# Router weights loaded as rows and transposed on the tensor engine through PSUM, with the high part of the output weights moved to GpSimd

A Trainium2 kernel in raw Bass, reviewed for correctness before it was run.

## The reference

~~~python
import numpy as np
import jax
import jax.numpy as jnp
def _softmax(x, axis=-1):
    return jax.nn.softmax(x, axis=axis)
def _gelu(x):
    return jax.nn.gelu(x, approximate=True)
def _silu(x):
    return jax.nn.silu(x)
def _sigmoid(x):
    return jax.nn.sigmoid(x)
def _layernorm(x, axis=-1, eps=1e-05):
    m = jnp.mean(x, axis=axis, keepdims=True)
    v = jnp.var(x, axis=axis, keepdims=True)
    return (x - m) / jnp.sqrt(v + eps)
def _scatter_add(tgt, idx, src, axis=0):
    return tgt.at[idx].add(src)
def _segment_sum(src, seg, n):
    return jax.ops.segment_sum(src, seg, n)
kernel_name = 'mk_prb_d1_jaxref_r2_206248'
def setup_inputs(seed: int=0):
    np.random.seed(seed)
    _w = jnp.asarray
    def _L0_attn_setup():
        import jax, jax.numpy as jnp
        import numpy as np
        B, L, E, H = (4, 2048, 512, 16)
        D = E // H
        EPS = 0.0001
        key = jax.random.key(seed)
        k1, k2, k3 = jax.random.split(key, 3)
        x = jax.random.normal(k1, (B, L, E), dtype=jnp.float32)
        W_qkv = jax.random.normal(k2, (E, 3 * E), dtype=jnp.float32) * (1.0 / np.sqrt(E))
        b_qkv = jnp.zeros((3 * E,), dtype=jnp.float32)
        W_out = jax.random.normal(k3, (E, E), dtype=jnp.float32) * (1.0 / np.sqrt(E))
        b_out = jnp.zeros((E,), dtype=jnp.float32)
        return {'x': x, 'W_qkv': W_qkv, 'b_qkv': b_qkv, 'W_out': W_out, 'b_out': b_out}
    _L0_attn_in = _L0_attn_setup()
    def _L0_ffn_setup():
        import jax, jax.numpy as jnp
        import numpy as np
        N_EXPERT_CAPACITY = 2
        key = jax.random.key(seed)
        k1, k2, k3, k4 = jax.random.split(key, 4)
        B, S, D, E, F = (8, 512, 512, 8, 1024)
        x = jax.random.normal(k1, (B, S, D), dtype=jnp.float32)
        choice_w = jax.random.uniform(k2, (E, D), dtype=jnp.float32, minval=-1.0, maxval=1.0) * (1.0 / np.sqrt(D))
        w1 = jax.random.uniform(k3, (E, D, F), dtype=jnp.float32, minval=-1.0, maxval=1.0) * (1.0 / np.sqrt(D))
        w2 = jax.random.uniform(k4, (E, F, D), dtype=jnp.float32, minval=-1.0, maxval=1.0) * (1.0 / np.sqrt(F))
        return {'x': x, 'choice_w': choice_w, 'w1': w1, 'w2': w2}
    _L0_ffn_in = _L0_ffn_setup()
    _d = {'L0_attn_x': _L0_attn_in['x'], 'L0_attn_W_qkv': _L0_attn_in['W_qkv'], 'L0_attn_b_qkv': _L0_attn_in['b_qkv'], 'L0_attn_W_out': _L0_attn_in['W_out'], 'L0_attn_b_out': _L0_attn_in['b_out'], 'L0_ffn_choice_w': _L0_ffn_in['choice_w'], 'L0_ffn_w1': _L0_ffn_in['w1'], 'L0_ffn_w2': _L0_ffn_in['w2']}
    _x0 = _d['L0_attn_x']
    _d['L0_attn_x'] = jax.random.normal(jax.random.fold_in(jax.random.key(seed), 1), (2, 4096, 512), dtype=_x0.dtype)
    del _x0
    return _d
def reference(L0_attn_x, L0_attn_W_qkv, L0_attn_b_qkv, L0_attn_W_out, L0_attn_b_out, L0_ffn_choice_w, L0_ffn_w1, L0_ffn_w2):
    def _L0_attn_ref(x, W_qkv, b_qkv, W_out, b_out):
        import jax, jax.numpy as jnp
        import numpy as np
        B, L, E, H = (4, 2048, 512, 16)
        D = E // H
        EPS = 0.0001
        Bb, Ll, Ee = x.shape
        qkv = x @ W_qkv + b_qkv
        q, k, v = jnp.split(qkv, 3, axis=-1)
        q = q.reshape(Bb, Ll, H, D).transpose(0, 2, 1, 3)
        k = k.reshape(Bb, Ll, H, D).transpose(0, 2, 1, 3)
        v = v.reshape(Bb, Ll, H, D).transpose(0, 2, 1, 3)
        positions = jnp.arange(Ll, dtype=jnp.float32).reshape(1, 1, Ll, 1)
        cos_w = jnp.cos(jnp.pi / 2 * positions / Ll)
        sin_w = jnp.sin(jnp.pi / 2 * positions / Ll)
        q_prime = jax.nn.relu(q)
        k_prime = jax.nn.relu(k)
        q_cos, q_sin = (q_prime * cos_w, q_prime * sin_w)
        k_cos, k_sin = (k_prime * cos_w, k_prime * sin_w)
        kv_cos = jnp.einsum('bhld,bhle->bhde', k_cos, v)
        kv_sin = jnp.einsum('bhld,bhle->bhde', k_sin, v)
        context = jnp.einsum('bhld,bhde->bhle', q_cos, kv_cos) + jnp.einsum('bhld,bhde->bhle', q_sin, kv_sin)
        k_cos_sum = k_cos.sum(axis=2)
        k_sin_sum = k_sin.sum(axis=2)
        norm = jnp.einsum('bhld,bhd->bhl', q_cos, k_cos_sum) + jnp.einsum('bhld,bhd->bhl', q_sin, k_sin_sum)
        output = context / (norm[..., None] + EPS)
        output = output.transpose(0, 2, 1, 3).reshape(Bb, Ll, Ee)
        return output @ W_out + b_out
    def _L0_ffn_ref(x, choice_w, w1, w2):
        import jax, jax.numpy as jnp
        import numpy as np
        N_EXPERT_CAPACITY = 2
        B, S, D = x.shape
        E = choice_w.shape[0]
        k = S * N_EXPERT_CAPACITY // E
        probs = jax.nn.softmax(jnp.einsum('bsd,ed->bse', x, choice_w), axis=-1)
        G, I = jax.lax.top_k(jnp.swapaxes(probs, -1, -2), k)
        x_in = jnp.take_along_axis(x[:, None, :, :], I[..., None], axis=2)
        h = jax.nn.silu(jnp.einsum('bekd,edf->bekf', x_in, w1))
        x_mlp = jnp.einsum('bekf,efd->bekd', h, w2)
        b_idx = jnp.arange(B)[:, None, None]
        out = jnp.zeros_like(x).at[b_idx, I].add(G[..., None] * x_mlp)
        return out
    x = L0_attn_x
    xn = _layernorm(x, axis=-1)
    x = x + _L0_attn_ref(xn, L0_attn_W_qkv, L0_attn_b_qkv, L0_attn_W_out, L0_attn_b_out) + _L0_ffn_ref(xn, L0_ffn_choice_w, L0_ffn_w1, L0_ffn_w2)
    return x
_drawn_inputs = setup_inputs
def setup_inputs(seed=0):
    import zlib
    import numpy as np
    out = dict(_drawn_inputs(seed))
    spreads = {'L0_attn_b_qkv': (0.0, 0.1), 'L0_attn_b_out': (0.0, 0.1)}
    factors = {}
    for name, (base, spread) in spreads.items():
        noise = np.random.default_rng([zlib.crc32(name.encode()), seed]).standard_normal(out[name].shape)
        drawn = base * np.exp(spread * noise) if base else spread * noise
        out[name] = jnp.asarray(drawn.astype(out[name].dtype))
    for name, factor in factors.items():
        out[name] = (out[name] * factor).astype(out[name].dtype)
    return out
~~~

## The kernel before

This version passed the check below.

Parts that the change does not touch are left out, as marked.

~~~python
from contextlib import ExitStack
import numpy as np
import concourse.bass as bass
from concourse import mybir
ALU = mybir.AluOpType
ACT = mybir.ActivationFunctionType
AX = mybir.AxisListType
F32 = mybir.dt.float32
F32R = mybir.dt.float32r
BF16 = mybir.dt.bfloat16
I32 = mybir.dt.int32
P = 128
B, L, D = 2, 4096, 512
H, HD = 16, 32
E, F = 8, 1024
CAP = L * 2 // E
KD = D // P
G = KD
HPG = P // HD
KF = F // P
BLK = 512
TPB = BLK // P
NBLK = L // BLK
NT = L // P
ROW = D + E
LN_EPS = 1e-5
NORM_EPS = 1e-4
UNITS = B * CAP // BLK
HALVES = CAP // BLK
SLOT_TILES = CAP // P
BITS = 30
VW = P + 2
CON_LOADS = 4 + KD
HALF = D // 2
Q, K, V, O = range(4)
AHEAD, DMA_AHEAD = 1, 16
ROUTE = BITS + 4
C_IDENT, C_BLOCK, C_LOWER, C_IOTA, C_COS, C_SIN, C_EIGHT, C_TILE, C_PCOL, C_HEAD, C_END = np.cumsum(
    [0, P, P, P, P, NT, NT, 8, NT, 1, HPG]).tolist()
def constants():
    p = np.arange(P)
    c = np.zeros((P, C_END), np.float32)
    same = p[:, None] // NT == p[None, :] // NT
    c[:, C_IDENT:C_BLOCK] = np.eye(P)
    c[:, C_BLOCK:C_LOWER] = same
    c[:, C_LOWER:C_IOTA] = same & (p[:, None] < p[None, :])
    c[:, C_IOTA:C_COS] = p[None, :]
    angle = (np.float32(np.pi / 2) * np.arange(L, dtype=np.float32) / np.float32(L)).reshape(NT, P).T
    c[:, C_COS:C_SIN] = np.cos(angle)
    c[:, C_SIN:C_EIGHT] = np.sin(angle)
    c[:, C_EIGHT:C_TILE] = np.arange(8)
    c[:, C_TILE:C_PCOL] = np.arange(NT)
    c[:, C_PCOL] = p
    c[:, C_HEAD:C_END] = p[:, None] // HD == np.arange(HPG)[None, :]
    bits = np.zeros((P, NT), np.int32)
    bits[:, :BITS] = 1 << np.arange(BITS - 1, -1, -1)
    return c, bits
class Steps:
# ... lines 59 to 72 left out
def build(nc, x, w_qkv, b_qkv, w_out, b_out, choice_w, w1, w2, consts, bits, out, scratch):
    xf = x.rearrange("b l d -> (b l) d")
    of = out.rearrange("b l d -> (b l) d")
    with ExitStack() as ctx:
        def sem(name):
            return ctx.enter_context(nc.semaphore(name))
        def keep(name, shape, dt=F32):
            return ctx.enter_context(nc.sbuf_tensor(name, shape, dt))
        ps = ctx.enter_context(nc.psum_tensor("ps", [P, 8, 512], F32))
# ... lines 82 to 86 left out
        zero = keep("zero", [P, 2 * VW], BF16)
        ident = con[:, C_IDENT:C_BLOCK]
        same_block = con[:, C_BLOCK:C_LOWER]
        earlier = con[:, C_LOWER:C_IOTA]
        with ExitStack() as early:
            def sb(name, shape, dt=F32):
                return early.enter_context(nc.sbuf_tensor(name, shape, dt))
            wq_hi = sb("wq_hi", [P, KD, 3 * D + E], F32R)
            wq_lo = sb("wq_lo", [P, KD, 3 * D + E], F32R)
            qT = sb("qT", [P, G, L])
            wo_hi = sb("wo_hi", [P, KD, D], F32R)
            wo_lo = sb("wo_lo", [P, KD, D], F32R)
            xT_hi = sb("xT_hi", [P, KD, BLK], F32R)
            xT_lo = sb("xT_lo", [P, KD, BLK], F32R)
            xq = sb("xq", [P, 2, D])
            xn = sb("xn", [P, TPB, D])
            k_hi = sb("k_hi", [P, 2, D], F32R)
            k_lo = sb("k_lo", [P, 2, D], F32R)
            vv_hi = sb("vv_hi", [P, 2, G, 2, 132], F32R)
            vv_lo = sb("vv_lo", [P, 2, G, 2, 132], F32R)
            work = sb("work", [P, 2, G, 132])
            xo = sb("xo", [P, 2, D])
            bk = sb("bk", [P, D])
            bv = sb("bv", [P, D])
            bo = sb("bo", [P, D])
            bq = sb("bq", [P, KD])
            ch = sb("ch", [P, KD, E])
            logit = sb("logit", [P, NT, E])
            prob = sb("prob", [P, NT, E])
            probE = sb("probE", [P, E, NT])
            probT = sb("probT", [P, 2, P])
            mark = sb("mark", [P, 2, P])
            stats = sb("stats", [P, 2, 6])
            mv = sb("mv", [P, 2, 2])
            var1 = sb("var1", [P, 2])
            std = sb("std", [P, 2])
            rstd = sb("rstd", [P, 2])
            newt = sb("newt", [P, 2])
            rden = sb("rden", [P, G, HPG])
            top = sb("top", [P, NT])
            thr = sb("thr", [P, 2], I32)
            cand = sb("cand", [P, 2], I32)
            hit = sb("hit", [P, 2], I32)
            cnt = sb("cnt", [P, 4])
            pre = sb("pre", [P, 4])
        kf = work[:, 0, :, :].rearrange("p g c -> p (g c)")[:, 0:D]
        vf = work[:, 1, :, :]
        sum_hi, sum_lo = vv_hi[:, 0, :, :, :], vv_lo[:, 0, :, :, :]
        def raw_weights(part):
            return qT[:, part, L // 2:].rearrange("p (k d) -> p k d", k=KD)
        def q_part(pair, par):
            return pair[:, 1, :, :, :].rearrange("p g t c -> p (g t c)")[:, par * D:(par + 1) * D].rearrange(
                "p (g c) -> p g c", g=G)
        with ExitStack() as late:
            def sb(name, shape, dt=F32):
                return late.enter_context(nc.sbuf_tensor(name, shape, dt))
            w1_raw = sb("w1_raw", [P, KD, F])
            w2_raw = sb("w2_raw", [P, KF, D])
            w1_hi = sb("w1_hi", [P, KD, F], F32R)
            w1_lo = sb("w1_lo", [P, KD, F], F32R)
            w2_hi = sb("w2_hi", [P, KF, D], F32R)
            w2_lo = sb("w2_lo", [P, KF, D], F32R)
            rows = sb("rows", [P, 2, TPB, ROW])
            xi_hi = sb("xi_hi", [P, KD, BLK], F32R)
            xi_lo = sb("xi_lo", [P, KD, BLK], F32R)
            h_hi = sb("h_hi", [P, KF, BLK], F32R)
            h_lo = sb("h_lo", [P, KF, BLK], F32R)
            hf = sb("hf", [P, 2, BLK])
            y = sb("y", [P, TPB, D])
            one_lo = sb("one_lo", [P, 2, 8, P], BF16)
            one_hi = sb("one_hi", [P, NT, 8], BF16)
            pay = sb("pay", [P, NT, 16], BF16)
            idx_f = sb("idx_f", [P, 8])
            idx_next = sb("idx_next", [P, B * SLOT_TILES], I32)
            idx = sb("idx", [P, B * SLOT_TILES], I32)
        table_in, con_in = sem("table_in"), sem("con_in")
        w_in = [sem(f"w{part}_in") for part in "qkvo"]
        x_in, xn_ready = sem("x_in"), sem("xn_ready")
        xn_stored = [sem(f"xn_stored{s}") for s in range(2)]
        dve_steps = sem("dve_steps")
        wo_ready = sem("wo_ready")
        w_ready, w_hi_ready = sem("w_ready"), sem("w_hi_ready")
        var_ready, std_ready = sem("var_ready"), sem("std_ready")
        tr_done, xT_hi_ready, xT_ready = sem("tr_done"), sem("xT_hi_ready"), sem("xT_ready")
        mm_done, lg_read = sem("mm_done"), sem("lg_read")
        k_read, v_read = sem("k_read"), sem("v_read")
        q_read = sem("q_read")
        k_hi_ready, k_ready, vv_ready = sem("k_hi_ready"), sem("k_ready"), sem("vv_ready")
        kv_zero, kv_done = sem("kv_zero"), sem("kv_done")
        sums_ready = sem("sums_ready")
        q_hi_ready, q_ready, ctx_done = sem("q_hi_ready"), sem("q_ready"), sem("ctx_done")
        sin_ready, o_raw, o_ready = sem("sin_ready"), sem("o_raw"), sem("o_ready")
        otr_done, oT_hi_ready, oT_ready = sem("otr_done"), sem("oT_hi_ready"), sem("oT_ready")
        out_done, res_ready, fin = sem("out_done"), sem("res_ready"), sem("fin")
        xo_in = [sem(f"xo_in{s}") for s in range(2)]
        out_stored = [sem(f"out_stored{s}") for s in range(2)]
        soft_sub, soft_exp, prob_ready, prob_stored = sem("soft_sub"), sem("soft_exp"), sem("prob_ready"), sem("prob_stored")
        route_dve, route_pe = sem("route_dve"), sem("route_pe")
        rank_out = sem("rank_out")
        w1_in, w2_in = sem("w1_in"), sem("w2_in")
        w1_hi_ready, w1_ready, w2_hi_ready, w2_ready = sem("w1_hi_ready"), sem("w1_ready"), sem("w2_hi_ready"), sem("w2_ready")
        rows_in = [sem(f"rows_in{s}") for s in range(2)]
        list_dve, list_pe, idx_ready, idx_copied = sem("list_dve"), sem("list_pe"), sem("idx_ready"), sem("idx_copied")
        gtr_done, xi_hi_ready, xi_ready = sem("gtr_done"), sem("xi_hi_ready"), sem("xi_ready")
        up_done, silu_done, h_ready = sem("up_done"), sem("silu_done"), sem("h_ready")
        down_done, y_ready = sem("down_done"), sem("y_ready")
# ... lines 193 to 198 left out
        def stage2_steps(eng, step):
            for t in range(2):
                step(t, t % 2)
            with eng.Fori(0, (NT - 4) // 2) as j:
                for s in range(2):
                    step(j * 2 + (2 + s), s)
            for t in range(NT - 2, NT + 2):
                step(t, t % 2)
        @block.sync
        def _(sp):
            for signal in (mm_done, kv_done, vv_ready, q_read, k_read, v_read, lg_read, o_raw, otr_done, out_done, fin, list_pe, idx_ready,
                           silu_done, h_ready, down_done, y_ready, expert_added):
                sp.sem_inc(signal, AHEAD)
            for signal in (prob_stored, *out_stored):
                sp.sem_inc(signal, DMA_AHEAD)
            def store_normed(j, s):
                sp.wait_ge(xn_ready, j * TPB + (2 * s + 2))
                sp.dma_start(scratch[bass.ds(j * BLK + 2 * s * P, 2 * P), 0:D].rearrange("(t p) d -> p t d", p=P),
                             xn[:, 2 * s:2 * s + 2, :]).then_inc(xn_stored[s], 16)
            def load_x(row):
                sp.dma_start(xq[:, :, :], xf[bass.ds(row, 2 * P), :].rearrange("(t p) d -> p t d", p=P)
                             ).then_inc(x_in, 16)
            def load_weights(part):
                src = w_out if part == O else w_qkv[:, part * D:(part + 1) * D]
                sp.dma_start(raw_weights(part), src.rearrange("(k p) d -> p k d", p=P)).then_inc(w_in[part], 16)
            load_x(0)
            sp.dma_start(xo[:, :, :], xf[2 * P:4 * P, :].rearrange("(t p) d -> p t d", p=P)).then_inc(x_in, 16)
            sp.dma_start(con[:, :], consts).then_inc(table_in, 16)
            sp.dma_start(bit[:, :], bits).then_inc(table_in, 16)
            load_weights(Q)
            load_weights(V)
            with nc.allow_non_contiguous_dma("small transposed loads"):
                sp.dma_start(bq[:, :], b_qkv[0:D].rearrange("(m p) -> p m", p=P)).then_inc(con_in, 16)
                for k in range(KD):
                    sp.dma_start(ch[:, k, :], choice_w[:, k * P:(k + 1) * P].rearrange("e p -> p e")
                                 ).then_inc(con_in, 16)
            for n, dst in ((1, bk), (2, bv)):
                sp.dma_start(dst[:, :], b_qkv[n * D:(n + 1) * D].rearrange("(a d) -> a d", a=1).to_broadcast([P, D])
                             ).then_inc(con_in, 16)
            sp.dma_start(bo[:, :], b_out.rearrange("(a d) -> a d", a=1).to_broadcast([P, D])).then_inc(con_in, 16)
            load_weights(K)
            load_weights(O)
            store_normed(0, 0)
            store_normed(0, 1)
            def load_w1(e):
                sp.dma_start(w1_raw[:, :, :], w1[bass.ds(e, 1), :, :].rearrange("e (k p) f -> p (e k) f", p=P)
                             ).then_inc(w1_in, 16)
            def load_w2(e):
                sp.dma_start(w2_raw[:, :, :], w2[bass.ds(e, 1), :, :].rearrange("e (k p) d -> p (e k) d", p=P)
                             ).then_inc(w2_in, 16)
            for b in range(B):
                with sp.Fori(0, NBLK) as i:
                    nxt = b * NBLK + i + 1
                    src = (nxt % (B * NBLK)) * BLK
                    for s in range(2):
                        sp.wait_ge(xn_ready, nxt * TPB + 2 * s)
                        load_x(src + 2 * s * P)
                        sp.wait_ge(xn_ready, nxt * TPB + (2 * s + 2))
                        sp.dma_start(scratch[bass.ds(src + 2 * s * P, 2 * P), 0:D].rearrange("(t p) d -> p t d", p=P),
                                     xn[:, 2 * s:2 * s + 2, :]).then_inc(xn_stored[s], 16)
                if b == B - 1:
# ... lines 260 to 270 left out
                def store_out(t, par):
                    sp.wait_ge(fin, AHEAD + b * NT + t + 1)
                    sp.dma_start(of[bass.ds(b * L + t * P, P), :], xo[:, par, :]).then_inc(out_stored[par], 16)
                with sp.Fori(0, NT // 2 - 1) as j:
                    for par in range(2):
                        store_out(j * 2 + par, par)
                        sp.wait_ge(out_stored[par], DMA_AHEAD + (b * (NT // 2) + j + 1) * 16)
                        load_res(j * 2 + (2 + par), par)
                for par in range(2):
                    store_out(NT - 2 + par, par)
            with sp.Fori(0, E) as e:
                nxt_e = (e + 1) % E
                sp.wait_ge(w1_ready, (e + 1) * KF)
                load_w1(nxt_e)
                sp.wait_ge(w2_ready, (e + 1) * KF)
                load_w2(nxt_e)
            sp.wait_ge(w1_in, 16 * (E + 1))
            sp.wait_ge(w2_in, 16 * (E + 1))
            for s in range(2):
                sp.wait_ge(xn_stored[s], 16 * (B * NBLK + 1))
                sp.wait_ge(out_stored[s], DMA_AHEAD + 16 * B * NT // 2)
            sp.wait_ge(prob_stored, DMA_AHEAD + 16 * B)
            for b in range(B):
                sp.wait_ge(added[b], 16 * E * SLOT_TILES)
        @block.gpsimd
        def _(pool):
            pool.wait_ge(w_hi_ready, 4)
            nc.gpsimd.tensor_tensor(wo_lo[:, :, :], raw_weights(O), wo_hi[:, :, :].bitcast(F32), ALU.subtract
                                    ).then_inc(wo_ready, 1)
            pool.wait_ge(con_in, CON_LOADS * 16)
            with pool.Fori(0, B) as b:
                with pool.Fori(0, NT // 2) as j:
                    for par in range(2):
                        n = b * NT + j * 2 + par
                        pool.wait_ge(xo_in[par], (b * (NT // 2) + j + 1) * 16)
                        nc.gpsimd.tensor_tensor(xo[:, par, :], xo[:, par, :], bo[:, :], ALU.add).then_inc(res_ready, 1)
            def gather(table, col, buf, tt):
                nc.gpsimd.indirect_dma_start(rows[:, buf, tt, :], None, scratch[:, :],
                                             bass.IndirectOffsetOnAxis(ap=table[:, col:col + 1], axis=0)
                                             ).then_inc(rows_in[buf], 16)
            def copy_list(b):
                cols = slice(b * SLOT_TILES, (b + 1) * SLOT_TILES)
                nc.gpsimd.tensor_copy(idx[:, cols], idx_next[:, cols]).then_inc(idx_copied, 1)
            for s in range(2):
                pool.wait_ge(xn_stored[s], 16 * (B * NBLK + 1))
                pool.wait_ge(out_stored[s], DMA_AHEAD + 16 * B * NT // 2)
            pool.wait_ge(prob_stored, DMA_AHEAD + 16 * B)
            pool.wait_ge(idx_ready, AHEAD + 1)
            copy_list(0)
            for tt in range(TPB):
                gather(idx_next, tt, 0, tt)
            with pool.Fori(0, E) as e:
                for u in range(UNITS):
                    b = u // HALVES
                    pool.wait_ge(y_ready, AHEAD + e * (UNITS * TPB) + u * TPB)
                    if u % HALVES == 0:
                        pool.wait_ge(idx_copied, e * B + (b + 1))
                    if u == 1:
                        pool.wait_ge(idx_ready, AHEAD + e * B + 2)
                        apart(pool)
                        copy_list(1)
                    elif u == UNITS - 1:
                        pool.wait_ge(idx_ready, AHEAD + e * B + 3)
                        pool.wait_ge(added[0], (e + 1) * (16 * SLOT_TILES))
                        apart(pool)
                        copy_list(0)
                    apart(pool)
                    for tt in range(TPB):
                        col = ((u + 1) % UNITS) * TPB + tt
                        gather(idx_next, col, (u + 1) % 2, tt)
                    for tt in range(TPB):
                        pool.wait_ge(y_ready, AHEAD + e * (UNITS * TPB) + (u * TPB + tt + 1))
                        apart(pool)
                        nc.gpsimd.indirect_dma_start(
                            of[:, :], bass.IndirectOffsetOnAxis(ap=idx[:, u * TPB + tt:u * TPB + tt + 1], axis=0),
                            y[:, tt, :], None, compute_op=ALU.add).then_inc(added[b], 16)
                pool.wait_ge(added[B - 1], (e + 1) * (16 * SLOT_TILES))
                pool.sem_inc(expert_added, 1)
            pool.wait_ge(rows_in[0], 64 * (E * UNITS // 2 + 1))
        @block.scalar
        def _(act):
            def sqrt(j, s):
                act.wait_ge(var_ready, j * 2 + s + 1)
                nc.scalar.activation(std[:, :], var1[:, :], ACT.Sqrt).then_inc(std_ready, 1)
            def turned_hi(j, t, matmuls, bank=7):
                act.wait_ge(tr_done, j * TPB + t + 1)
                if matmuls is not None:
                    act.wait_ge(mm_done, AHEAD + matmuls)
                nc.scalar.copy(xT_hi[:, :, t * P:(t + 1) * P],
                               ps[:, bank, :].rearrange("p (k c) -> p k c", k=KD)).then_inc(xT_hi_ready, 1)
            sqrt(0, 0)
            sqrt(0, 1)
            for part in (Q, V, K):
                act.wait_ge(w_in[part], 16)
                if part == V:
                    act.wait_ge(con_in, CON_LOADS * 16)
                    nc.scalar.copy(wq_hi[:, :, 3 * D:3 * D + E], ch[:, :, :])
                nc.scalar.copy(wq_hi[:, :, part * D:(part + 1) * D], raw_weights(part)).then_inc(w_hi_ready, 1)
                if part == Q:
                    for t in range(TPB):
                        turned_hi(0, t, None, 4 + t)
            act.wait_ge(w_in[O], 16)
            nc.scalar.copy(wo_hi[:, :, :], raw_weights(O)).then_inc(w_hi_ready, 1)
            with act.Fori(0, B) as b:
                with act.Fori(0, NBLK) as i:
                    n = b * NBLK + i
                    def q_out(m):
                        act.wait_ge(mm_done, AHEAD + n * 12 + (m + 1))
                        nc.scalar.activation(qT[:, m, bass.ds(i * BLK, BLK)], ps[:, (5, 6, 5, 4)[m], :], ACT.Relu,
                                             bias=bq[:, m:m + 1]).then_inc(q_read, 1)
                    sqrt(n + 1, 0)
                    q_out(0)
                    q_out(1)
                    q_out(2)
                    sqrt(n + 1, 1)
                    q_out(3)
                    for t in range(TPB):
                        turned_hi(n + 1, t, n * 12 + (2 * t + 6))
                        act.wait_ge(k_read, AHEAD + n * TPB + t + 1)
                        act.wait_ge(kv_done, AHEAD + n * TPB + max(t - 1, 0))
                        nc.scalar.activation(k_hi[:, t % 2, :], kf, ACT.Relu).then_inc(k_hi_ready, 1)
                def q_hi(t, par):
                    if first(t, 2):
                        act.wait_ge(ctx_done, b * NT + t - 1)
                    nc.scalar.copy(q_part(vv_hi, par), qT[:, :, bass.ds(t * P, P)]).then_inc(q_hi_ready, 1)
                act.wait_ge(soft_sub, b + 1)
                nc.scalar.activation(logit[:, :, :], logit[:, :, :], ACT.Exp).then_inc(soft_exp, 1)
                act.wait_ge(kv_done, AHEAD + (b + 1) * NT)
                q_hi(0, 0)
                def step(t, par):
# ... lines 401 to 407 left out
                    if first(t, 1) and not (isinstance(t, int) and t > NT):
                        act.wait_ge(otr_done, AHEAD + b * NT + t)
                        if first(t, 3):
                            act.wait_ge(out_done, AHEAD + b * NT + t - 2)
                        nc.scalar.copy(k_hi[:, 1 - par, :], ps[:, 6, :]).then_inc(oT_hi_ready, 1)
                stage2_steps(act, step)
            def w1_high(e, m):
                sl = slice(m * P, (m + 1) * P)
                nc.scalar.copy(w1_hi[:, :, sl], w1_raw[:, :, sl]).then_inc(w1_hi_ready, 1)
            def rows_hi(unit, tt):
                act.wait_ge(gtr_done, unit * TPB + tt + 1)
                nc.scalar.copy(xi_hi[:, :, tt * P:(tt + 1) * P],
                               ps[:, 6 + tt % 2, :].rearrange("p (k c) -> p k c", k=KD)).then_inc(xi_hi_ready, 1)
            act.wait_ge(w1_in, 16)
            for m in range(KF):
                w1_high(0, m)
            for tt in range(TPB):
                rows_hi(0, tt)
            with act.Fori(0, E) as e:
                for u in range(UNITS):
                    n = e * UNITS + u
                    for m in range(KF):
# ... lines 430 to 432 left out
                        if u == 0:
                            if m == 0:
                                act.wait_ge(w2_in, (e + 1) * 16)
                                act.wait_ge(down_done, AHEAD + n * TPB)
                            nc.scalar.copy(w2_hi[:, m, :], w2_raw[:, m, :]).then_inc(w2_hi_ready, 1)
                    if u == 0:
                        act.wait_ge(expert_added, AHEAD + e)
# ... lines 440 to 455 left out
        def _(dve):
            me = Steps(dve, dve_steps)
            def norm_half(j, s, src, loads, reuse):
                dve.wait_ge(x_in, loads * 16)
                for tt in range(2):
                    me.did(nc.vector.bn_stats(stats[:, tt, :], src[:, tt, :]))
# ... lines 462 to 472 left out
                me.did(nc.vector.tensor_tensor(newt[:, :], newt[:, :], var1[:, :], ALU.mult))
                me.wait()
                me.did(nc.vector.tensor_scalar(newt[:, :], newt[:, :], -0.5, 1.5, ALU.mult, ALU.add))
                me.wait()
                me.did(nc.vector.tensor_tensor(rstd[:, :], rstd[:, :], newt[:, :], ALU.mult))
                me.wait()
                if reuse:
                    dve.wait_ge(xn_stored[s], j * 16)
                    dve.wait_ge(tr_done, j * TPB - 2 + 2 * s)
                for tt in range(2):
                    nc.vector.tensor_scalar(xn[:, 2 * s + tt, :], src[:, tt, :], mv[:, tt, 0:1], rstd[:, tt:tt + 1],
                                            ALU.subtract, ALU.mult).then_inc(xn_ready, 1)
            def turned_lo(j, t, bank=7):
                dve.wait_ge(xT_hi_ready, j * TPB + t + 1)
                sl = slice(t * P, (t + 1) * P)
                nc.vector.tensor_tensor(xT_lo[:, :, sl], ps[:, bank, :].rearrange("p (k c) -> p k c", k=KD),
                                        xT_hi[:, :, sl].bitcast(F32), ALU.subtract).then_inc(xT_ready, 1)
            norm_half(0, 0, xq, 2, False)
            norm_half(0, 1, xo, 2, False)
            dve.wait_ge(table_in, 2 * 16)
            nc.vector.tensor_copy(iota_bf[:, :], con[:, C_IOTA:C_COS])
            nc.vector.memset(zero[:, :], 0.0)
            for step, part in enumerate((Q, V, K)):
                dve.wait_ge(w_hi_ready, step + 1)
                if part == V:
                    nc.vector.tensor_tensor(wq_lo[:, :, 3 * D:3 * D + E], ch[:, :, :],
                                            wq_hi[:, :, 3 * D:3 * D + E].bitcast(F32), ALU.subtract)
                if part == K:
                    nc.vector.memset(rank_lo[:, :, E:E + 1, :], -1.0)
                    nc.vector.memset(rank_hi[:, :, E:E + 1, :], -1.0)
                hi, lo = (a[:, :, part * D:(part + 1) * D] for a in (wq_hi, wq_lo))
                nc.vector.tensor_tensor(lo[:, :, :], raw_weights(part), hi[:, :, :].bitcast(F32), ALU.subtract
                                        ).then_inc(w_ready, 1)
                if part == Q:
                    for t in range(TPB):
                        turned_lo(0, t, 4 + t)
            N_BLOCK, N_PAIR, N_BATCH, N_EXPERT = 2 * 9 + 2 * TPB, 10, 389, 40
            with dve.Fori(0, B) as b:
                me.enter(b, N_BATCH)
                me.did(nc.vector.memset(vf[:, :, P:P + 1], 1.0))
                me.did(nc.vector.memset(vf[:, :, P + 1:VW], 0.0))
                me.wait()
                apart(dve)
                with dve.Fori(0, NBLK) as i:
                    me.enter(i, N_BLOCK)
                    n = b * NBLK + i
                    for s in range(2):
                        norm_half(n + 1, s, xq, n * 2 + (s + 3), True)
                    for t in range(TPB):
                        par = t % 2
                        dve.wait_ge(mm_done, AHEAD + n * 12 + (2 * t + 5))
# ... lines 524 to 540 left out
                        dve.wait_ge(mm_done, AHEAD + n * 12 + (2 * t + 6))
                        nc.vector.tensor_tensor(kf, ps[:, 4, :], bk[:, :], ALU.add).then_inc(k_read, 1)
                        turned_lo(n + 1, t)
                        dve.wait_ge(k_hi_ready, n * TPB + t + 1)
                        nc.vector.scalar_tensor_tensor(k_lo[:, par, :], kf, 0.0, k_hi[:, par, :].bitcast(F32),
                                                       ALU.max, ALU.subtract).then_inc(k_ready, 1)
                    me.leave(NBLK)
# ... lines 548 to 696 left out
                def dve_steps2():
                    for t in range(2):
                        step(t, t % 2)
                    with dve.Fori(0, (NT - 4) // 2) as j:
                        me.enter(j, N_PAIR)
                        for s in range(2):
# ... lines 703 to 758 left out
            for m in range(2, KF):
                w1_low(m, m + 1)
            with dve.Fori(0, E) as e:
                me.enter(e, N_EXPERT)
                for u in range(UNITS):
# ... lines 764 to 786 left out
                                w1_low(m, e * KF + (KF + m + 1))
                    if made:
                        list_tail(of_b, turn, e * B + 1)
                me.leave(E)
        @block.tensor
        def _(pe):
            def product(dst, lhs, rhs, start, stop):
                (a_hi, a_lo), (b_hi, b_lo) = lhs, rhs
                nc.tensor.matmul(dst, a_hi, b_hi, start=start, stop=False, skip_group_check=True)
                nc.tensor.matmul(dst, a_hi, b_lo, start=False, stop=False, skip_group_check=True)
                return nc.tensor.matmul(dst, a_lo, b_hi, start=False, stop=stop, skip_group_check=True)
            def pair(ab, *where):
                return tuple(a[where] for a in ab)
            xT, wq, wo = (xT_hi, xT_lo), (wq_hi, wq_lo), (wo_hi, wo_lo)
            al = slice(None)
            def turn_x(j, t, bank=7):
                pe.wait_ge(xn_ready, j * TPB + (t + 1))
                if bank == 7 and not isinstance(j, int):
                    pe.wait_ge(xT_ready, j * TPB + t)
                for k in range(KD):
                    last = nc.tensor.transpose(ps[:, bank, k * P:(k + 1) * P], xn[:, t, k * P:(k + 1) * P], ident)
                last.then_inc(tr_done, 1)
            pe.wait_ge(table_in, 2 * 16)
            for t in range(TPB):
                turn_x(0, t, 4 + t)
            pe.wait_ge(w_ready, 1)
            pe.wait_ge(xT_ready, TPB)
            with pe.Fori(0, B) as b:
                for g in range(G):
                    nc.tensor.matmul(ps[:, g, 0:2 * VW], iota_bf[:, :], zero[:, :], start=True, stop=False,
                                     skip_group_check=True)
                def q_first(half):
                    cols = slice(half * HALF, (half + 1) * HALF)
                    for k in range(KD):
                        last = product(ps[:, 5, cols], pair(wq, al, k, slice(0, P)), pair(xT, al, k, cols),
                                       k == 0, k == KD - 1)
                    if half == 1:
                        last.then_inc(mm_done, 1)
                q_first(0)
                with pe.Fori(0, NBLK) as i:
                    n = b * NBLK + i
                    def kv(t):
                        par = t % 2
                        pe.wait_ge(k_ready, n * TPB + t + 1)
                        pe.wait_ge(vv_ready, AHEAD + n * TPB + t + 1)
                        for g in range(G):
                            cols = slice(g * P, (g + 1) * P)
                            last = product(ps[:, g, 0:2 * VW].rearrange("p (a c) -> p a c", a=2),
                                           pair((k_hi, k_lo), al, par, cols),
                                           pair((vv_hi, vv_lo), al, par, g, al, slice(0, VW)), False, False)
                        last.then_inc(kv_done, 1)
# ... lines 838 to 850 left out
                    for t in range(TPB):
# ... lines 852 to 865 left out
                        if t == 0:
                            pe.wait_ge(w_ready, 3)
                            pe.wait_ge(wo_ready, 1)
                            pe.wait_ge(q_read, AHEAD + n * KD + 4)
                        else:
# ... lines 871 to 885 left out
                def step(t, par):
# ... lines 887 to 894 left out
                    if first(t, 1) and not (isinstance(t, int) and t > NT):
# ... lines 896 to 898 left out
                        for g in range(G):
                            last = nc.tensor.transpose(ps[:, 6, g * P:(g + 1) * P], work[:, 1, g, 0:P], ident)
                        last.then_inc(otr_done, 1)
                    if isinstance(t, int) and t == NT:
                        exchange(BITS + 1)
                        nc.tensor.matmul(ps[:, 7, 0:4], same_block, cnt[:, 0:4], start=True, stop=True)
                        nc.tensor.matmul(ps[:, 7, 4:6], earlier, cnt[:, 2:4], start=True, stop=True
                                         ).then_inc(route_pe, 1)
                    if isinstance(t, int) and t == NT + 1:
                        exchange(BITS + 2)
                        nc.tensor.matmul(ps[:, 7, 0:2], earlier, cnt[:, 0:2], start=True, stop=True
                                         ).then_inc(route_pe, 1)
                    if first(t, 2):
# ... lines 912 to 917 left out
                    if isinstance(t, int) and t == 1:
                        exchange(0)
                        for h in range(2):
                            last = nc.tensor.transpose(
                                ps[:, 7, h * P:(h + 1) * P],
                                probE[:, 4 * h:4 * h + 4, :].rearrange("p e t -> p (e t)"), ident)
                        last.then_inc(route_pe, 1)
                    if first(t, 1) and not (isinstance(t, int) and t > BITS):
                        exchange(t)
                        nc.tensor.matmul(ps[:, 7, 0:2], same_block, cnt[:, 0:2], start=True, stop=True
                                         ).then_inc(route_pe, 1)
                pe.wait_ge(sums_ready, b + 1)
                stage2_steps(pe, step)
                exchange(BITS + 3)
                for h in range(2):
                    last = nc.tensor.transpose(ps[:, 7, h * P:(h + 1) * P], mark[:, h, :], ident)
                last.then_inc(route_pe, 1)
                pe.wait_ge(fin, AHEAD + (b + 1) * NT)
                pe.wait_ge(rank_out, b + 1)
            def make_list(turn, c):
# ... lines 938 to 940 left out
                for j in range(8):
                    last = nc.tensor.matmul(ps[:, 4, 0:16], one_lo[:, c % 2, j, :], pay[:, c * 8 + j, :],
                                            start=(c == 0 and j == 0), stop=(c == 3 and j == 7),
                                            skip_group_check=True)
                last.then_inc(list_pe, 1)
            def turn_rows(buf, loaded, before, tt):
# ... lines 947 to 949 left out
                for k in range(KD):
                    last = nc.tensor.transpose(ps[:, 6 + tt % 2, k * P:(k + 1) * P],
                                               rows[:, buf, tt, k * P:(k + 1) * P], ident)
                last.then_inc(gtr_done, 1)
            for c in range(4):
# ... lines 955 to 957 left out
            xi, w1s, w2s, hs = (xi_hi, xi_lo), (w1_hi, w1_lo), (w2_hi, w2_lo), (h_hi, h_lo)
            with pe.Fori(0, E) as e:
                for u in range(UNITS):
                    n = e * UNITS + u
# ... lines 962 to 983 left out
_INS = ['L0_attn_x', 'L0_attn_W_qkv', 'L0_attn_b_qkv', 'L0_attn_W_out', 'L0_attn_b_out', 'L0_ffn_choice_w',
        'L0_ffn_w1', 'L0_ffn_w2']
def kernel(**inputs):
# ... lines 987 to 991 left out
    for name, a in [(n, np.ascontiguousarray(inputs[n])) for n in _INS] + [("consts", table), ("bits", bits)]:
        arrays[f"in_{name}_dram"] = a
        args.append(nc.dram_tensor(f"in_{name}_dram", a.shape, mybir.dt.from_np(a.dtype), kind="ExternalInput").ap())
    args.append(nc.dram_tensor("out_0_dram", (B, L, D), F32, kind="ExternalOutput").ap())
    args.append(nc.dram_tensor("normed_rows", (B * L, ROW), F32, kind="Internal").ap())
# ... lines 997 to 1000 left out
~~~

## The change

The change replaces four transposed loads of `choice_w`, which read single elements, with one contiguous load of its eight rows into the idle `kf` area. The tensor engine turns these rows into the unused last 32 columns of PSUM bank 3, and ScalarE and VectorE split them from there into `wq_hi` and `wq_lo`. The rounding of `wo_hi` moves from ScalarE to GpSimd. ScalarE now waits for the bias loads only just before the main loop, so start-up waits on fewer slow loads.

~~~diff
--- before.py
+++ after.py
@@ -29,9 +29,9 @@
 HALVES = CAP // BLK
 SLOT_TILES = CAP // P
 BITS = 30
 VW = P + 2
-CON_LOADS = 4 + KD
+CON_LOADS = 4
 HALF = D // 2
 Q, K, V, O = range(4)
 AHEAD, DMA_AHEAD = 1, 16
 ROUTE = BITS + 4
@@ -109,9 +109,8 @@
             bk = sb("bk", [P, D])
             bv = sb("bv", [P, D])
             bo = sb("bo", [P, D])
             bq = sb("bq", [P, KD])
-            ch = sb("ch", [P, KD, E])
             logit = sb("logit", [P, NT, E])
             prob = sb("prob", [P, NT, E])
             probE = sb("probE", [P, E, NT])
             probT = sb("probT", [P, 2, P])
@@ -130,8 +129,10 @@
             cnt = sb("cnt", [P, 4])
             pre = sb("pre", [P, 4])
         kf = work[:, 0, :, :].rearrange("p g c -> p (g c)")[:, 0:D]
         vf = work[:, 1, :, :]
+        ch_rows = kf[0:E, :]
+        ch = ps[:, 3, 512 - KD * E:].rearrange("p (k e) -> p k e", k=KD)
         sum_hi, sum_lo = vv_hi[:, 0, :, :, :], vv_lo[:, 0, :, :, :]
         def raw_weights(part):
             return qT[:, part, L // 2:].rearrange("p (k d) -> p k d", k=KD)
         def q_part(pair, par):
@@ -159,13 +160,14 @@
             idx_f = sb("idx_f", [P, 8])
             idx_next = sb("idx_next", [P, B * SLOT_TILES], I32)
             idx = sb("idx", [P, B * SLOT_TILES], I32)
         table_in, con_in = sem("table_in"), sem("con_in")
+        ch_in, ch_turned = sem("ch_in"), sem("ch_turned")
         w_in = [sem(f"w{part}_in") for part in "qkvo"]
         x_in, xn_ready = sem("x_in"), sem("xn_ready")
         xn_stored = [sem(f"xn_stored{s}") for s in range(2)]
         dve_steps = sem("dve_steps")
-        wo_ready = sem("wo_ready")
+        wo_ready, wo_hi_ready = sem("wo_ready"), sem("wo_hi_ready")
         w_ready, w_hi_ready = sem("w_ready"), sem("w_hi_ready")
         var_ready, std_ready = sem("var_ready"), sem("std_ready")
         tr_done, xT_hi_ready, xT_ready = sem("tr_done"), sem("xT_hi_ready"), sem("xT_ready")
         mm_done, lg_read = sem("mm_done"), sem("lg_read")
@@ -225,14 +227,12 @@
             sp.dma_start(xo[:, :, :], xf[2 * P:4 * P, :].rearrange("(t p) d -> p t d", p=P)).then_inc(x_in, 16)
             sp.dma_start(con[:, :], consts).then_inc(table_in, 16)
             sp.dma_start(bit[:, :], bits).then_inc(table_in, 16)
             load_weights(Q)
+            sp.dma_start(ch_rows, choice_w[:, :]).then_inc(ch_in, 16)
             load_weights(V)
-            with nc.allow_non_contiguous_dma("small transposed loads"):
+            with nc.allow_non_contiguous_dma("small transposed load"):
                 sp.dma_start(bq[:, :], b_qkv[0:D].rearrange("(m p) -> p m", p=P)).then_inc(con_in, 16)
-                for k in range(KD):
-                    sp.dma_start(ch[:, k, :], choice_w[:, k * P:(k + 1) * P].rearrange("e p -> p e")
-                                 ).then_inc(con_in, 16)
             for n, dst in ((1, bk), (2, bv)):
                 sp.dma_start(dst[:, :], b_qkv[n * D:(n + 1) * D].rearrange("(a d) -> a d", a=1).to_broadcast([P, D])
                              ).then_inc(con_in, 16)
             sp.dma_start(bo[:, :], b_out.rearrange("(a d) -> a d", a=1).to_broadcast([P, D])).then_inc(con_in, 16)
@@ -293,9 +293,11 @@
             for b in range(B):
                 sp.wait_ge(added[b], 16 * E * SLOT_TILES)
         @block.gpsimd
         def _(pool):
-            pool.wait_ge(w_hi_ready, 4)
+            pool.wait_ge(w_in[O], 16)
+            nc.gpsimd.tensor_copy(wo_hi[:, :, :], raw_weights(O)).then_inc(wo_hi_ready, 1)
+            pool.wait_ge(wo_hi_ready, 1)
             nc.gpsimd.tensor_tensor(wo_lo[:, :, :], raw_weights(O), wo_hi[:, :, :].bitcast(F32), ALU.subtract
                                     ).then_inc(wo_ready, 1)
             pool.wait_ge(con_in, CON_LOADS * 16)
             with pool.Fori(0, B) as b:
@@ -362,16 +364,15 @@
             sqrt(0, 1)
             for part in (Q, V, K):
                 act.wait_ge(w_in[part], 16)
                 if part == V:
-                    act.wait_ge(con_in, CON_LOADS * 16)
-                    nc.scalar.copy(wq_hi[:, :, 3 * D:3 * D + E], ch[:, :, :])
+                    act.wait_ge(ch_turned, 1)
+                    nc.scalar.copy(wq_hi[:, :, 3 * D:3 * D + E], ch)
                 nc.scalar.copy(wq_hi[:, :, part * D:(part + 1) * D], raw_weights(part)).then_inc(w_hi_ready, 1)
                 if part == Q:
                     for t in range(TPB):
                         turned_hi(0, t, None, 4 + t)
-            act.wait_ge(w_in[O], 16)
-            nc.scalar.copy(wo_hi[:, :, :], raw_weights(O)).then_inc(w_hi_ready, 1)
+            act.wait_ge(con_in, CON_LOADS * 16)
             with act.Fori(0, B) as b:
                 with act.Fori(0, NBLK) as i:
                     n = b * NBLK + i
                     def q_out(m):
@@ -494,9 +495,9 @@
             nc.vector.memset(zero[:, :], 0.0)
             for step, part in enumerate((Q, V, K)):
                 dve.wait_ge(w_hi_ready, step + 1)
                 if part == V:
-                    nc.vector.tensor_tensor(wq_lo[:, :, 3 * D:3 * D + E], ch[:, :, :],
+                    nc.vector.tensor_tensor(wq_lo[:, :, 3 * D:3 * D + E], ch,
                                             wq_hi[:, :, 3 * D:3 * D + E].bitcast(F32), ALU.subtract)
                 if part == K:
                     nc.vector.memset(rank_lo[:, :, E:E + 1, :], -1.0)
                     nc.vector.memset(rank_hi[:, :, E:E + 1, :], -1.0)
@@ -808,8 +809,13 @@
                 last.then_inc(tr_done, 1)
             pe.wait_ge(table_in, 2 * 16)
             for t in range(TPB):
                 turn_x(0, t, 4 + t)
+                if t == 1:
+                    pe.wait_ge(ch_in, 16)
+                    for k in range(KD):
+                        last = nc.tensor.transpose(ch[:, k, :], ch_rows[:, k * P:(k + 1) * P], ident[0:E, 0:E])
+                    last.then_inc(ch_turned, 1)
             pe.wait_ge(w_ready, 1)
             pe.wait_ge(xT_ready, TPB)
             with pe.Fori(0, B) as b:
                 for g in range(G):
~~~

## The check

The check is the build for the chip, then a run in the instruction-level simulator with its race detector on. The run must end, and the outputs must be finite and agree with the reference within bounds. The ways it can end:

A. it passes
B. a data race: two accesses to the same memory (SBUF, PSUM or DRAM) that nothing orders, a PSUM bank conflict among them
C. a semaphore race: a wait that different increments can meet, or an increment or clear that is not ordered with a wait and can change what the wait sees
D. deadlock or hang: instructions wait on each other for ever, whether the build finds the cycle, the simulator stops, or the run times out
E. NaN or inf turns up in an output or on the way
F. wrong values: finite, but they differ from the reference by more than the check allows
G. a read of memory that was never written or still holds another tile's data, or an access out of bounds
H. the build refuses the kernel: no space, an operand or instruction that the hardware rules do not allow, or a check of the builder such as low-precision accumulation
I. the chip stops the program with an error

## The review, before the run

**PSUM bank 3, the new home of `ch`.** `ch = ps[:, 3, 512 - KD * E:]` is columns 480 to 511. It has one writer and two readers:
- PE writes it after `turn_x(0, 1, 5)` and signals `ch_turned`.
- ScalarE reads it after `act.wait_ge(ch_turned, 1)`, in part V.
- VectorE reads it after `dve.wait_ge(w_hi_ready, step + 1)` with step 1, which orders it behind ScalarE.

These three are ordered among themselves.

The next PE access to the bank is the clearing matmul `nc.tensor.matmul(ps[:, g, 0:2 * VW], iota_bf[:, :], zero[:, :], start=True, ...)`. At g = 3 it writes columns 0 to 259 of bank 3 on all partitions. Right before it PE waits only for `w_ready` 1 and `xT_ready` 4.
- `w_ready` reaches 1 after VectorE's part Q subtraction.
- `xT_ready` reaches 4 after `turned_lo(0, 3, 7)`, still part Q.
- That depends on ScalarE only up to `turned_hi(0, 3, None, 7)`.

ScalarE's `nc.scalar.copy(wq_hi[:, :, 3 * D:3 * D + E], ch)` comes after that copy. VectorE's read comes later still, before `w_ready` reaches 2. Nothing therefore orders the clearing matmul against either read.

The columns do not meet (0–259 against 480–511), so the values survive, and `start=True` clears bits rather than data. But the Trainium skill's PSUM page says collisions go by bank and 32-partition quadrant, disjoint columns included, and asks for semaphores per bank. In likely timing ScalarE's read falls before the matmul and VectorE's after it. A detector that goes by ordering still sees an unordered pair. The old `ch` was in SBUF, so waiting for `w_ready` 1 used to be enough. This is the place that deserves the least trust.

**`kf` as landing area.** The load fills partitions 0–7, 512 columns, and PE reads them after `ch_in` 16. VectorE first overwrites `kf` after `mm_done` for a K product, which PE issues later. Safe. `vf` is the other half of `work`.

**Transpose shapes.** The input is [8, 128], the identity [8, 8] and the output [128, 8], all fp32. Four outputs fill 32 columns. Safe.

**`con_in`.** Four loads remain (bq, bk, bv, bo), and `CON_LOADS = 4` matches. ScalarE waits for 64 before any `q_out`, so `bq` is ordered. The K product at t = 0 waits for `q_read` at `AHEAD + n * KD + 4`, so `bk` follows the biases. Reuse of bank 5 by the third Q product needs the first `q_out`, which should cover `bv`; that wait is in lines not shown and is not changed.

**`wo_hi` and `wo_lo`.** GpSimd waits for `w_in[O]`, copies, waits for its own `wo_hi_ready`, subtracts and signals `wo_ready`. The self-wait covers the GpSimd-to-GpSimd dependency. PE's `pe.wait_ge(wo_ready, 1)` at t = 0 covers both outputs. ScalarE overwrites `raw_weights(O)` from block 4 on, after `mm_done` values behind that wait. Safe.

**`w_hi_ready`.** It now ends at 3. VectorE waits for 1, 2 and 3, and the GpSimd wait for 4 is gone. No wait is stranded in the code shown.

**Deadlock.** The `ch_rows` load has no wait in front of it, and `turn_x(0, 2)` depends on nothing behind `ch_turned`. The new order closes no cycle.

**Space and aliasing.** Removing `ch` saves 128 bytes per partition. The early tensors after it lie near byte 199,568 of the shared region, and the late tensors end near 182,200. No new overlap arises.

**Numerics and reads.** The transpose with an identity passes fp32 values through, and the split into high and low parts is the same. `wo_hi` is still written as F32R. All 32 columns of `ch` are written before they are read.

Chances: A 26%, B 64%, C 1%, D 2%, E 1%, F 2%, G 1%, H 2%, I 1%.

Forecast: B

## The result

The version failed with a data race.

~~~text
PsumBankConflict: PSUM bank conflict (core 0): PE WRITE(ps) and the earlier Activation READ(ps) both use PSUM bank 3, partitions 0-31, and nothing orders them: the earlier instruction is Activation instruction #8 and engine PE is only synchronized with Activation instructions through #7. Two engines may not access one 2048-byte PSUM bank within the same 32-partition quadrant at the same time, reads included and whether or not their bytes overlap (here partitions 0-127 on Activation and 0-127 on PE): the bank is one single-ported RAM per partition and the hardware does not arbitrate. On trn2 the NEFF runs to completion and NRT reports TRAINIUM_NC_ERROR_TYPE_PSUM_COLLISION (NRT_EXEC_COMPLETED_WITH_ERR, code 1004), a colliding read can return corrupted data and a colliding Activation or DVE write is mostly dropped; measured for every pairing of a PE write, an Activation read or write and a DVE read or write in one block, clean across quadrants and across banks. Order the two with a semaphore wait, or put them on different banks. (neuron-cc's scheduler fences such pairs, in a pass concourse does not run; Tile serializes the accesses to each PSUM bank.)
Prior Instruction I-624 : ACT TensorCopy wait:S[ch_turned]>=1 out=[dt.float32r@wq_hi_set+1536:[[6176, 128], [1544, 4], [1, 8]]] in=[dt.float32@ps_set+2016:[[4096, 128], [1, 32]]] 
Current Instruction I-2746 :  PE Matmult out=[dt.float32@ps_set+1536:[[4096, 128], [1, 260]]] in=[dt.bfloat16@zero_set:[[260, 128], [1, 260]], dt.bfloat16@iota_bf_set:[[128, 128], [1, 128]]] start_tensor_calc=True stop_tensor_calc=False tile_size=(128, 128) tile_position=(0, 0) 
~~~

## The repair

A later version passed the same check. Against the failing version:

~~~diff
--- before.py
+++ after.py
@@ -155,19 +155,19 @@
             hf = sb("hf", [P, 2, BLK])
             y = sb("y", [P, TPB, D])
             one_lo = sb("one_lo", [P, 2, 8, P], BF16)
             one_hi = sb("one_hi", [P, NT, 8], BF16)
             pay = sb("pay", [P, NT, 16], BF16)
             idx_f = sb("idx_f", [P, 8])
             idx_next = sb("idx_next", [P, B * SLOT_TILES], I32)
             idx = sb("idx", [P, B * SLOT_TILES], I32)
         table_in, con_in = sem("table_in"), sem("con_in")
-        ch_in, ch_turned = sem("ch_in"), sem("ch_turned")
+        ch_in, ch_turned, ch_hi_ready = sem("ch_in"), sem("ch_turned"), sem("ch_hi_ready")
         w_in = [sem(f"w{part}_in") for part in "qkvo"]
         x_in, xn_ready = sem("x_in"), sem("xn_ready")
         xn_stored = [sem(f"xn_stored{s}") for s in range(2)]
         dve_steps = sem("dve_steps")
         wo_ready, wo_hi_ready = sem("wo_ready"), sem("wo_hi_ready")
         w_ready, w_hi_ready = sem("w_ready"), sem("w_hi_ready")
         var_ready, std_ready = sem("var_ready"), sem("std_ready")
         tr_done, xT_hi_ready, xT_ready = sem("tr_done"), sem("xT_hi_ready"), sem("xT_ready")
         mm_done, lg_read = sem("mm_done"), sem("lg_read")
@@ -358,25 +358,25 @@
                 act.wait_ge(tr_done, j * TPB + t + 1)
                 if matmuls is not None:
                     act.wait_ge(mm_done, AHEAD + matmuls)
                 nc.scalar.copy(xT_hi[:, :, t * P:(t + 1) * P],
                                ps[:, bank, :].rearrange("p (k c) -> p k c", k=KD)).then_inc(xT_hi_ready, 1)
             sqrt(0, 0)
             sqrt(0, 1)
             for part in (Q, V, K):
                 act.wait_ge(w_in[part], 16)
-                if part == V:
-                    act.wait_ge(ch_turned, 1)
-                    nc.scalar.copy(wq_hi[:, :, 3 * D:3 * D + E], ch)
                 nc.scalar.copy(wq_hi[:, :, part * D:(part + 1) * D], raw_weights(part)).then_inc(w_hi_ready, 1)
                 if part == Q:
                     for t in range(TPB):
                         turned_hi(0, t, None, 4 + t)
+                        if t == 1:
+                            act.wait_ge(ch_turned, 1)
+                            nc.scalar.copy(wq_hi[:, :, 3 * D:3 * D + E], ch).then_inc(ch_hi_ready, 1)
             act.wait_ge(con_in, CON_LOADS * 16)
             with act.Fori(0, B) as b:
                 with act.Fori(0, NBLK) as i:
                     n = b * NBLK + i
                     def q_out(m):
                         act.wait_ge(mm_done, AHEAD + n * 12 + (m + 1))
                         nc.scalar.activation(qT[:, m, bass.ds(i * BLK, BLK)], ps[:, (5, 6, 5, 4)[m], :], ACT.Relu,
                                              bias=bq[:, m:m + 1]).then_inc(q_read, 1)
                     sqrt(n + 1, 0)
@@ -489,30 +489,31 @@
                 nc.vector.tensor_tensor(xT_lo[:, :, sl], ps[:, bank, :].rearrange("p (k c) -> p k c", k=KD),
                                         xT_hi[:, :, sl].bitcast(F32), ALU.subtract).then_inc(xT_ready, 1)
             norm_half(0, 0, xq, 2, False)
             norm_half(0, 1, xo, 2, False)
             dve.wait_ge(table_in, 2 * 16)
             nc.vector.tensor_copy(iota_bf[:, :], con[:, C_IOTA:C_COS])
             nc.vector.memset(zero[:, :], 0.0)
             for step, part in enumerate((Q, V, K)):
                 dve.wait_ge(w_hi_ready, step + 1)
-                if part == V:
-                    nc.vector.tensor_tensor(wq_lo[:, :, 3 * D:3 * D + E], ch,
-                                            wq_hi[:, :, 3 * D:3 * D + E].bitcast(F32), ALU.subtract)
                 if part == K:
                     nc.vector.memset(rank_lo[:, :, E:E + 1, :], -1.0)
                     nc.vector.memset(rank_hi[:, :, E:E + 1, :], -1.0)
                 hi, lo = (a[:, :, part * D:(part + 1) * D] for a in (wq_hi, wq_lo))
                 nc.vector.tensor_tensor(lo[:, :, :], raw_weights(part), hi[:, :, :].bitcast(F32), ALU.subtract
                                         ).then_inc(w_ready, 1)
                 if part == Q:
                     for t in range(TPB):
                         turned_lo(0, t, 4 + t)
+                        if t == 1:
+                            dve.wait_ge(ch_hi_ready, 1)
+                            nc.vector.tensor_tensor(wq_lo[:, :, 3 * D:3 * D + E], ch,
+                                                    wq_hi[:, :, 3 * D:3 * D + E].bitcast(F32), ALU.subtract)
             N_BLOCK, N_PAIR, N_BATCH, N_EXPERT = 2 * 9 + 2 * TPB, 10, 389, 40
             with dve.Fori(0, B) as b:
                 me.enter(b, N_BATCH)
                 me.did(nc.vector.memset(vf[:, :, P:P + 1], 1.0))
                 me.did(nc.vector.memset(vf[:, :, P + 1:VW], 0.0))
                 me.wait()
                 apart(dve)
                 with dve.Fori(0, NBLK) as i:
                     me.enter(i, N_BLOCK)
~~~

## Which parts matter

Each of these was run through the same check:

- only the part of the repair at lines 367 to 369 (from `if part == V:`) of the failing version: read memory that it had not written, or went out of bounds ("RuntimeError: Attempt to read data for sbuf tensor wq_hi (id: 12) accessed memory that's uninitialized")
- the repair without its part at lines 367 to 369 (from `if part == V:`) of the failing version: failed with a data race ("PsumBankConflict: PSUM bank conflict (core 0): Activation READ(ps) and the earlier DVE READ(ps) both use PSUM bank 3, partitions 0-31, and nothing orders them: the earlier instruction is DVE instruction #30 and engine Activation is only synchronized with DVE instructions through #24. Two engines may not access one 2048-byte PSUM bank within the same 32-partition quadrant at the same time, reads included and whether or not their bytes overlap (here partitions 0-127 on DVE and 0-127 on Activation): the bank is one single-ported RAM per partition and the ha")
- the repair without its part at lines 374 to 374 (from `act.wait_ge(con_in, CON_LOADS * 16)`) of the failing version: deadlocked ("DeadlockException: Deadlock detected! / simulate(): machine quiescent with 15 timeline(s) still parked — deadlock: /   core 0 I-1369: parked on SemWait { wait: SyncWait { sync_type: semaphore, id: 104, ant_name: Some("ch_hi_ready"), wait_mode: sem_ge_imm, wait_value: Some(1), wait_reg: None }, receive_overhead_ns: 7 }")
- the repair without its part at lines 498 to 500 (from `if part == V:`) of the failing version: failed with a data race ("RaceCondition: Single-core race (core 0) / WRITE(wq_lo) without proper synchronization with prior op WRITE(wq_lo) which is DVE instruction #30, but this WRITE is only synchronized with DVE instructions through #24. / Prior Instruction I-1371 : DVE TensorTensor wait:S[ch_hi_ready]>=1 out=[dt.float32r@wq_lo_set+1536:[[6176, 128], [1544, 4], [1, 8]]] in=[dt.float32@ps_set+2016:[[4096, 128], [1, 32]], dt.float32@wq_hi_set+1536:[[6176, 128], [1544, 4], [1, 8]]] op=AluOpType.subtract ")
- the repair without its part at lines 510 to 510 (from `N_BLOCK, N_PAIR, N_BATCH, N_EXPERT = 2 * 9 + 2 * TPB, 10, 389, 40`) of the failing version: read memory that it had not written, or went out of bounds ("RuntimeError: Attempt to read data for sbuf tensor wq_lo (id: 13) accessed memory that's partially uninitialized")
- only the part of the repair at lines 164 to 164 (from `ch_in, ch_turned = sem("ch_in"), sem("ch_turned")`) of the failing version: failed with a data race, as before

## Why

**The fault.** The change puts `ch` in PSUM: `ch = ps[:, 3, 512 - KD * E:]`. The slice starts at element 3·512 + 480 = 2016 of a partition, which is the `ps_set+2016` that the tool prints.

ScalarE reads it in part V with `nc.scalar.copy(wq_hi[:, :, 3 * D:3 * D + E], ch)`. PE later clears banks 0 to 3 with `nc.tensor.matmul(ps[:, g, 0:2 * VW], ...)`. At g = 3 this writes 260 elements from 1536, columns 0 to 259 of bank 3. The bytes are disjoint, but bank and partitions are the same.

**Why nothing orders them.** Before the clear, PE waits for `pe.wait_ge(w_ready, 1)` and `pe.wait_ge(xT_ready, TPB)`. Both are satisfied by work of part Q.

ScalarE's instructions in code order are:
- two `sqrt` calls, #1 and #2
- the Q copy into `wq_hi`, #3
- four `turned_hi` copies, #4 to #7
- the copy from `ch`, #8

`xT_ready` 4 comes from `turned_lo(0, 3, 7)`, which waits for `xT_hi_ready` 4, raised by #7. PE therefore knows ScalarE through #7, and the read is #8, exactly the tool's numbers. The clear concerned is in the first trip of the `b` loop: inside that trip PE waits for `w_ready` 3, so a later trip is ordered.

By the code, VectorE's subtraction from `ch` in part V has the same gap, since it comes after the increments that raise `w_ready` to 1 and `xT_ready` to 4. The simulator stopped at the ScalarE pair, and no run shows that one reported. With the old `ch` in SBUF, `w_ready` 1 was enough, because the reads of `ch` did not touch PSUM.

**What the repair does.** It moves both reads into part Q, after t = 1 of the turned loops.
- ScalarE's read now signals `ch_hi_ready`, for which VectorE waits.
- VectorE's read precedes `turned_lo(0, 2, 6)` and `turned_lo(0, 3, 7)`.
- The `xT_ready` 4 for which PE already waited now comes after both reads.

PE's code is untouched. This is a real order by semaphores, not a silenced check.

`ch_hi_ready` is needed because `w_hi_ready` 1, from the Q copy, and `xT_hi_ready` 2, from `turned_hi(0, 1, None, 5)`, both come ahead of the moved read. `ch_hi_ready` orders VectorE after ScalarE, both for the new columns of `wq_hi` and for bank 3.

**What the partial runs decide.** The four moved pieces belong together.
- Only the old ScalarE copy removed: `wq_hi` is read uninitialized.
- Old ScalarE copy kept beside the new one: its second read of bank 3 conflicts with VectorE's read.
- New ScalarE copy missing: VectorE is parked on `ch_hi_ready`, which no instruction raises any more.
- Old VectorE subtraction kept: a second write of the same `wq_lo` columns, not synchronized with the first.
- New VectorE subtraction missing: `wq_lo` is partially uninitialized.
- Only the new semaphore declared: the race as before.

The move of `wo_hi` to GpSimd, `CON_LOADS = 4` and the moved `con_in` wait are untouched by the repair and stand in the passing version. They have nothing to do with this failure.

**Not settled.** Raising PE's wait to `pe.wait_ge(w_ready, 2)` should also order both reads, since VectorE raises it after its read of `ch`. It would hold back PE's first matmuls until part V is split. Not run.

## On a chip

It could do harm: by the Trainium skill's page "PSUM — Partial Sum Buffer", two engines on one bank and quadrant at once raise `PSUM_COLLISION` even at disjoint columns, the run ends with status 1004, and the colliding read mostly returns wrong data, here router weights. That needs the accesses to overlap in time, and nothing shown measures whether they would at start-up.

## The review in hindsight

The forecast was right, for the reason the tool gives. The deciding step was to ask which ScalarE instruction PE's waits reach: "That depends on ScalarE only up to `turned_hi(0, 3, None, 7)`". It then placed the copy from `ch` after that point. The tool says the same as "only synchronized with Activation instructions through #7".

The second step that mattered was refusing to let disjoint columns close the question ("0–259 against 480–511"), because the rule goes by bank and quadrant.

The review also named VectorE's read as unordered. That follows from the code, but the simulator stopped at the ScalarE pair, so that half, and the guess that VectorE's read falls after the matmul, stay unconfirmed. The places in which it found no fault (`kf`, `con_in`, the GpSimd split) are kept by the version that passed.

## What to carry to other kernels

When an operand moves from SBUF into a spare corner of a PSUM bank, list every other access to that bank by another engine, whatever its columns, and find the semaphore that orders each pair, reads against reads included. Then check which instruction of the reader the waiting engine's semaphore value really reaches: a value raised before the new read does not cover it. Moving a read ahead of an increment that is already waited for can supply the order without a new wait on the writer. The move must take the whole chain along: the old copies go, and each consumer has to be checked for a wait on something raised after the new place.
